# A change to a kernel

A Trainium2 kernel in raw Bass. Each change is traced through the code before it is run; then its result is given, and at the end why.

## The inputs

From the reference program:

~~~python
kernel_name = 'mk_seq_postln_d2_jaxref_r8_83b263'
~~~

The reference program's inputs, by name, type and shape:

~~~text
L0_attn_x: float32 [8, 512, 128]
L0_attn_w_in: float32 [384, 128]
L0_attn_b_in: float32 [384]
L0_attn_w_out: float32 [128, 128]
L0_attn_b_out: float32 [128]
L0_ffn_wq: float32 [128, 128]
L0_ffn_wk: float32 [128, 128]
L0_ffn_wv: float32 [128, 128]
L0_ffn_wp: float32 [128, 128]
L0_ffn_wo: float32 [128, 128]
L0_ffn_ln1_g: float32 [128]
L0_ffn_ln1_b: float32 [128]
L0_ffn_ln2_g: float32 [128]
L0_ffn_ln2_b: float32 [128]
L0_ffn_sel_w: float32 [128, 32]
L0_ffn_keys: float32 [32, 128, 128]
L0_ffn_values: float32 [32, 128, 128]
L1_attn_W_in: float32 [128, 684]
L1_attn_W_out: float32 [256, 128]
L1_attn_dt_bias: float32 [4]
L1_attn_D_param: float32 [4]
L1_attn_Bn_g: float32 [64]
L1_attn_Bn_b: float32 [64]
L1_attn_Cn_g: float32 [64]
L1_attn_Cn_b: float32 [64]
L1_ffn_wqkv: float32 [2, 128, 1536]
L1_ffn_q_scale: float32 [2, 64]
L1_ffn_k_scale: float32 [2, 64]
L1_ffn_wo: float32 [2, 512, 128]
L1_ffn_ln_g: float32 [2, 128]
L1_ffn_ln_b: float32 [2, 128]
L1_ffn_w1: float32 [2, 128, 682]
L1_ffn_b1: float32 [2, 682]
L1_ffn_w2: float32 [2, 341, 128]
L1_ffn_b2: float32 [2, 128]
~~~

## The kernel

This version passes the check below. Parts that the changes do not touch are left out, as marked.

~~~python
from contextlib import ExitStack
import numpy as np
import concourse.bass as bass
from concourse import mybir
ALU = mybir.AluOpType
# ... lines 6 to 11 stand in the diff
NB = 8
T = 512
NT = T // P
EPS = 1e-5
class NormSems:
    def __init__(self, sem, name):
        self.y = sem(f"{name}_y_ready")
        self.mean = sem(f"{name}_mean_ready")
        self.cent = sem(f"{name}_centred")
        self.sq = sem(f"{name}_squared")
# ... lines 22 to 30 left out
def norm_act(nc, act, s, n, cent, sq, var_ps, eps):
# ... lines 32 to 34 left out
    nc.scalar.activation(var_ps, var_ps, ACT.Ln, bias=eps).then_inc(s.log, 1)
    act.wait_ge(s.log, n)
    nc.scalar.activation(var_ps, var_ps, ACT.Exp, scale=-0.5).then_inc(s.rstd, 1)
def norm_dve(nc, dve, s, n, y, cent, mean_ps, var_ps, out):
    dve.wait_ge(s.mean, n)
    nc.vector.tensor_tensor(cent, y, mean_ps, ALU.subtract).then_inc(s.cent, 1)
    dve.wait_ge(s.rstd, n)
    nc.vector.tensor_tensor(out, cent, var_ps, ALU.mult).then_inc(s.out, 1)
class Core:
# ... lines 44 to 50 stand in the diff
        self.ones = self.sb("ones_mean", [P, P])
        self.eps = self.sb("eps", [P, 1])
        self.ident = self.sb("ident", [P, P])
    def sb(self, name, shape, dt=F32):
        return self.ctx.enter_context(self.nc.sbuf_tensor(name, shape, dt))
class Phase:
    def __init__(self, core, ctx):
        self.nc, self.ctx, self.sems = core.nc, ctx, []
        ctx.callback(self.clear)
    def sb(self, name, shape, dt=F32):
        return self.ctx.enter_context(self.nc.sbuf_tensor(name, shape, dt))
    def sem(self, name):
        s = self.nc.alloc_semaphore(name)
        self.sems.append(s)
        return s
    def clear(self):
        nums = sorted(s.num for s in self.sems)
        with self.nc.Block() as block:
            @block.sync
            def _(sp):
                at = 0
                while at < len(nums):
# ... lines 73 to 76 left out
                    at = end + 1
        for s in self.sems:
            self.nc.release_semaphore(s)
def phase_first_attention(c, d):
    nc = c.nc
    with ExitStack() as ctx:
        ph = Phase(c, ctx)
        wv = ph.sb("wv0", [P, P])
        wo = ph.sb("wo0", [P, P])
# ... lines 86 to 93 left out
        v_ready, v_biased, o_ready = ph.sem("p1_v"), ph.sem("p1_v_biased"), ph.sem("p1_o")
        na, nb_ = NormSems(ph.sem, "p1a"), NormSems(ph.sem, "p1b")
        affine = ph.sem("p1_affine")
        v_ps, o_ps, mean_ps, var_ps = (c.bank[i] for i in range(4))
        N_LOADS = 8
        with nc.Block() as block:
# ... lines 100 to 124 left out
            def _(act):
# ... lines 126 to 128 left out
                with act.Fori(0, NB) as b:
                    act.wait_ge(v_ready, b + 1)
                    nc.scalar.activation(v_sb[:], v_ps[:], ACT.Identity, bias=bias_v).then_inc(v_biased, 1)
# ... lines 132 to 134 left out
            def _(dve):
                dve.wait_ge(loaded, 16 * N_LOADS)
                with dve.Fori(0, NB) as b:
                    dve.wait_ge(o_ready, b + 1)
# ... lines 139 to 143 left out
                    nc.vector.tensor_scalar(c.resid[:, b], y[:], 1.0, None, ALU.mult).then_inc(nb_.y, 1)
                    norm_dve(nc, dve, nb_, b + 1, y[:], cent[:], mean_ps[:], var_ps[:], cent[:])
                    dve.wait_ge(nb_.out, b + 1)
# ... lines 147 to 154 stand in the diff
    SCALE = 8.0 ** -0.5
    with ExitStack() as ctx:
        ph = Phase(c, ctx)
        cos_q = ph.sb("cos_q", [P, T])
# ... lines 159 to 220 stand in the diff
                with sp.Fori(0, TURNS // 2 - 1) as i:
                    for p in range(2):
                        t = 2 * i + p
                        sp.wait_ge(turned, HG * (t + 1))
                        load_w(t + 2, p)
                        sp.wait_ge(o_ready, t + 1)
                        load_wo(t + 2, p)
                sp.wait_ge(turned, HG * (TURNS - 1))
# ... lines 229 to 342 stand in the diff
                    step(2 * i + 1, i, 1, i + 1)
            @block.scalar
# ... lines 345 to 374 stand in the diff
                    step(2 * i, 0)
                    step(2 * i + 1, 1)
            @block.vector
            def _(dve):
                dve.wait_ge(tables, 16 * N_TABLES)
# ... lines 380 to 433 stand in the diff
                    step(2 * i + 1, i // 2, 1)
def phase_norm(c, name):
    nc = c.nc
    with ExitStack() as ctx:
        ph = Phase(c, ctx)
# ... lines 439 to 441 left out
        with nc.Block() as block:
            @block.tensor
            def _(pe):
                with pe.Fori(0, NB // 2) as i:
                    for p in range(2):
                        pe.wait_ge(s[p].y, i + 1)
                        nc.tensor.matmul(c.bank[p][:], c.ones[:], c.resid[:, 2 * i + p], start=True, stop=True).then_inc(s[p].mean, 1)
# ... lines 449 to 475 left out
NE = 32
TOP = 4
def gates_of_batches(c, d, ph, gate_parts):
# ... lines 479 to 496 left out
    rest = ph.sb("gate_rest", [NE, T])
    mid = ph.sb("gate_mid", [NE, T], BF16)
    high = ph.sb("gate_high", [NE, T], BF16)
    loaded, set_up = ph.sem("p3_loaded"), ph.sem("p3_set_up")
    ln = NormSems(ph.sem, "p3n")
    x2_ready, logits, exped = ph.sem("p3_x2"), ph.sem("p3_logits"), ph.sem("p3_exped")
# ... lines 503 to 542 left out
                def then(ins):
                    steps[0] += 1
                    ins.then_inc(chain, 1)
                    dve.wait_ge(chain, DVE_STEPS * b + steps[0])
# ... lines 547 to 587 left out
    keys = [ph.sb(f"keys{p}", [P, P]) for p in range(2)]
# ... lines 589 to 596 left out
    added = ph.sem("p3_added")
    h_ps, g_ps, v_ps = c.bank[0:2], c.bank[2:4], c.bank[4:6]
# ... lines 599 to 648 left out
def phase_experts(c, d):
    with ExitStack() as ctx:
        ph = Phase(c, ctx)
        gate_parts = ph.sb("gate_parts", [3 * NE, NB, T], BF16)
        gates_of_batches(c, d, ph, gate_parts)
        experts(c, d, ph, gate_parts)
    phase_norm(c, "ffn0_norm")
NH = 4
DS = 64
NR = NB * NH
DI = NH * DS
# ... lines 660 to 667 left out
    bias = ph.sb("dt_bias", [NR, 1])
    absd, absa = ph.sb("ss_absd", [NR, T]), ph.sb("ss_absa", [NR, T])
    one = ph.sb("ss_one", [NR, T])
    m, sp, trap, w1, w2, decay, nadt, cc, n1 = (ph.sb(f"ss_{n}", [NR, T]) for n in (
        "max0", "softplus_a", "trap", "w1", "w2", "decay", "neg_adt", "c", "n1"))
    loaded, set_up = ph.sem("p4_loaded"), ph.sem("p4_set_up")
# ... lines 674 to 677 left out
    dt_ps, a_ps, trap_ps = (c.bank[i][0:NR, :] for i in range(3))
# ... lines 679 to 702 left out
            def then(ins):
                steps[0] += 1
                ins.then_inc(act_chain, 1)
                act.wait_ge(act_chain, steps[0])
# ... lines 707 to 721 left out
            def then(ins):
                steps[0] += 1
                ins.then_inc(dve_chain, 1)
                dve.wait_ge(dve_chain, steps[0])
# ... lines 726 to 758 left out
    loaded, set_up, here = ph.sem("p4a_loaded"), ph.sem("p4a_set_up"), ph.sem("p4a_here")
    projected, copied = ph.sem("p4a_projected"), ph.sem("p4a_copied")
    chain = ph.sem("p4a_chain")
    reduced, turned = ph.sem("p4a_reduced"), ph.sem("p4a_sines")
# ... lines 763 to 800 left out
                def then(ins):
                    steps[0] += 1
                    ins.then_inc(chain, 1)
                    dve.wait_ge(chain, STEPS * b + steps[0] + 1)
# ... lines 805 to 816 left out
def state_space_outputs(c, d, ph, ncs, cols, cos, sin):
# ... lines 818 to 827 left out
    xs = ph.sb("ss_x", [P, T])
# ... lines 829 to 839 left out
    OFF = [0, 512, 896, 1152]
    WID = [512 - P * j for j in range(NT)]
# ... lines 842 to 849 left out
    v_ready, swapped, rotated = ph.sem("p4b_v"), ph.sem("p4b_swapped"), ph.sem("p4b_rotated")
# ... lines 851 to 854 left out
    y_ready, yg_ready, ygt_ready, ygt_copied, o_ready = (ph.sem(f"p4b_{n}") for n in ("y", "yg", "ygt", "ygt_copied", "o"))
# ... lines 856 to 858 left out
    bank = c.bank
# ... lines 860 to 955 left out
                def then(ins):
                    steps[0] += 1
                    ins.then_inc(chain, 1)
                    dve.wait_ge(chain, STEPS * b + steps[0])
# ... lines 960 to 1010 left out
def phase_state_space(c, d):
    with ExitStack() as ctx:
        ph = Phase(c, ctx)
        dt, ncs = ph.sb("ss_dt", [NR, T]), ph.sb("ss_ncs", [NR, T])
        cols = ph.sb("ss_cols", [P, 3, NT, NR])
        cos, sin = ph.sb("ss_cos", [P, NB, T]), ph.sb("ss_sin", [P, NB, T])
        with ExitStack() as inner:
            state_space_rows(c, d, Phase(c, inner), dt, ncs, cols)
        with ExitStack() as inner:
            state_space_angles(c, d, Phase(c, inner), dt, cos, sin)
        with ExitStack() as inner:
            state_space_outputs(c, d, Phase(c, inner), ncs, cols, cos, sin)
    phase_norm(c, "ss_norm")
DEPTH = 2
LH = 8
LD = 64
INNER = LH * LD
HID = 341
HC = [(0, 128), (128, 128), (256, HID - 256)]
UNITS = 2 * NT
KW = LD + P
# ... lines 1032 to 1046 left out
    bank = c.bank
    hx, sq, rinv, th, tsum, v, vh, p, ptb, pta, negmax, psum, prec, o, ot, ssm = (ph.b[n] for n in (
        "hx", "sq", "rinv", "th", "tsum", "v", "vh", "p", "ptb", "pta", "negmax", "psum", "prec", "o", "ot", "ssm"))
# ... lines 1050 to 1084 left out
                    nc.tensor.matmul(bank[4 + j % 2][:], hx[:, P * j:P * j + P], w.v[:], start=True, stop=True).then_inc(s["v_ready"], 1)
                pe.wait_ge(s["added"], n)
                def project(m):
                    q, mm = m % 2, m // 2
                    pe.wait_ge(s["halves"], 8 * (n - 1) + m - 1 + 2)
                    cols = slice(P * mm, P * mm + P)
                    nc.tensor.matmul(bank[2 * q][:], w.qk[:, q, cols], hx[:], start=True, stop=True)
                    nc.tensor.matmul(bank[2 * q + 1][:], w.qk_half[:, q, cols], hx[:], start=True, stop=True).then_inc(s["projected"], 1)
# ... lines 1093 to 1102 left out
                def scores(u):
                    j, hg = divmod(u, 2)
                    lo = LD if j == 0 else 0
                    if u == 0:
                        pe.wait_ge(s["qk_done"], 8 * n)
                    for k in range(2):
                        ps = score[u % 2][k]
                        for e in range(2):
                            h = head_of(hg, 2 * k + e)
                            rows = slice(LD * (h % 2), LD * (h % 2) + LD)
                            dst = ps[:, 256 * e + lo:256 * e + KW]
                            nc.tensor.matmul(dst, identb[:], masks[:, lo:KW], start=True, stop=False)
                            last = nc.tensor.matmul(dst, qf[rows, h // 2, P * j:P * j + P],
                                                    kf[rows, h // 2, P * j - LD + lo:P * j + P], start=False, stop=True)
                    last.then_inc(s["scored"], 1)
                def turn(u):
                    j = u // 2
                    pe.wait_ge(s["exped"], UNITS * (n - 1) + u + 1)
                    for hh in range(4):
                        last = nc.tensor.transpose(bank[4][:, P * hh:P * hh + P], p[u % 2][:, hh, LD:KW], c.ident[:])
                    if j:
                        for hh in range(4):
                            last = nc.tensor.transpose(bank[5][0:LD, P * hh:P * hh + P], p[u % 2][:, hh, 0:LD], c.ident[:])
                    last.then_inc(s["p_turned"], 1)
# ... lines 1127 to 1186 left out
                def exps(u):
                    j = u // 2
                    lo = LD if j == 0 else 0
                    act.wait_ge(s["negmax"], UNITS * (n - 1) + u + 1)
                    for hh in range(4):
                        ps = score[u % 2][hh // 2][:, 256 * (hh % 2) + lo:256 * (hh % 2) + KW]
                        last = nc.scalar.activation(p[u % 2][:, hh, lo:KW], ps, ACT.Exp, bias=negmax[u % 2][:, hh:hh + 1],
                                                    accum_out=psum[:, j % 2, head_of(u % 2, hh):head_of(u % 2, hh) + 1])
                    last.then_inc(s["exped"], 1)
# ... lines 1196 to 1222 left out
                    nc.vector.tensor_tensor(th[q][:, 1], bank[2 * q + 1][:], tab[:, 2 * q + 1], ALU.mult).then_inc(s["halves"], 1)
# ... lines 1224 to 1260 left out
                nc.vector.tensor_tensor(c.resid[:, b], c.resid[:, b], bank[7][:], ALU.add).then_inc(s["added"], 1)
# ... lines 1262 to 1314 left out
def local_feed_forward(c, ph, w, l):
# ... lines 1316 to 1318 left out
    a_ps, g_ps, o_ps = (c.bank[0], c.bank[1]), (c.bank[2], c.bank[3]), (c.bank[4], c.bank[5])
    STEPS = 6
    with nc.Block() as block:
# ... lines 1322 to 1356 left out
        def _(dve):
            with dve.Fori(0, NB // 2) as i:
# ... lines 1359 to 1364 left out
                for k in range(STEPS):
                    ch = k % 3
                    rows = HC[ch][1]
# ... lines 1368 to 1374 left out
def phase_local(c, d):
    nc = c.nc
    with ExitStack() as ctx:
        ph = Phase(c, ctx)
        w = LocalWeights(ph)
        tables = ph.sb("l_tables", [P, 4, T])
# ... lines 1381 to 1384 left out
        ph.b = dict(
# ... lines 1386 to 1392 left out
            psum=ph.sb("l_psum", [P, 2, LH]), prec=ph.sb("l_prec", [P, LH]), o=ph.sb("l_o", [P, INNER]),
            ot=ph.sb("l_ot", [P, NT, T]), ny=[ph.sb(f"l_ny{k}", [P, T]) for k in range(2)],
            gel=[ph.sb(f"l_gel{k}", [P, T]) for k in range(2)], hid=[ph.sb(f"l_hid{k}", [P, T]) for k in range(3)])
        ph.s = {n: ph.sem(f"p5_{n}") for n in (
            "loaded", "w_here", "hx_here", "tables_done", "v_ready", "v_copied", "projected", "squared", "ss", "ss_read",
            "ss_log", "rinv", "halves", "summed", "qk_done", "scored", "negmax", "exped", "p_turned", "ptb_copied",
            "pta_copied", "weighed", "prec", "o_normed", "o_turned", "ot_copied", "o_ready", "added",
            "up", "gelu", "gated", "down", "f_added")}
        ph.norms = [NormSems(ph.sem, f"p5n{p}") for p in range(2)]
        s = ph.s
        with nc.Block() as block:
# ... lines 1404 to 1414 left out
            def _(dve):
                dve.sem_inc(s["projected"], 1)
                dve.sem_inc(s["halves"], 2)
                dve.sem_inc(s["ss_read"], 2)
                dve.sem_inc(s["added"], 1)
                dve.sem_inc(s["gated"], 2)
                dve.sem_inc(s["f_added"], 2)
                for p in range(2):
                    dve.sem_inc(ph.norms[p].cent, 1)
                    dve.sem_inc(ph.norms[p].out, 1)
# ... lines 1425 to 1428 left out
def phase_local_attention(c, d):
    nc = c.nc
    with ExitStack() as ctx:
        with nc.Block() as block:
            @block.gpsimd
            def _(pool):
                nc.gpsimd.tensor_copy(c.outer[:], c.resid[:])
        phase_local(c, d)
        with nc.Block() as block:
            @block.vector
            def _(dve):
# ... lines 1440 to 1452 stand in the diff
    w_in = i["L0_attn_w_in"].reshape(16, 3, 8, P)
    b_in = i["L0_attn_b_in"].reshape(16, 3, 8)
    d["wv0"] = w_in[:, 2].reshape(P, P).T
    d["bv0"] = b_in[:, 2].reshape(P, 1)
    d["wo0"] = i["L0_attn_w_out"].T
    d["bo0"] = i["L0_attn_b_out"].reshape(P, 1)
    d["ln1_g"] = i["L0_ffn_ln1_g"].reshape(P, 1)
    d["ln1_b"] = i["L0_ffn_ln1_b"].reshape(P, 1)
# ... lines 1461 to 1473 stand in the diff
    sin, cos = np.sin(angle).astype(np.float32), np.cos(angle).astype(np.float32)
# ... lines 1475 to 1488 stand in the diff
    d["ln2_b"] = i["L0_ffn_ln2_b"].reshape(P, 1)
    d["sel_w"] = i["L0_ffn_sel_w"]
    d["keys"] = i["L0_ffn_keys"]
    d["values"] = i["L0_ffn_values"]
    pick_expert = np.zeros((NE, 3, NE, P), mybir.dt.np(BF16))
# ... lines 1494 to 1497 left out
    at = np.cumsum([0, DI, DI, DS, DS, NH, NH, NH, DS // 2])
    z, x, bp, cp, dd_dt, dd_a, trap, ang = (w[:, at[n]:at[n + 1]] for n in range(8))
    w_rows = np.zeros((P, 3, NB, NB, NH), np.float32)
    for q, part in enumerate((dd_dt, dd_a, trap)):
# ... lines 1502 to 1528 left out
    halves = lambda a: a.reshape(DEPTH, -1, LH, 2, LD // 2)[:, :, :, ::-1].reshape(DEPTH, -1, INNER)
# ... lines 1530 to 1543 left out
    for ch, (at, rows) in enumerate(HC):
# ... lines 1545 to 1548 left out
    half = np.arange(0, LD, 2, dtype=np.float32)
# ... lines 1550 to 1552 left out
    scale = base[:, None] ** ((t[None, :] - T // 2) / (LD // 2))
    cos, sin = np.cos(freq[:, None] * t), np.sin(freq[:, None] * t)
    tables = np.zeros((P, 4, T), np.float32)
    for k, f in enumerate((scale, 1.0 / scale)):
        tables[:, 2 * k] = np.tile(cos * f, (4, 1))
        tables[:, 2 * k + 1] = np.concatenate([-sin * f, sin * f, -sin * f, sin * f])
    d["l_tables"] = tables
# ... lines 1560 to 1562 left out
    d["l_ones_blk"] = np.kron(np.eye(2, dtype=np.float32), np.ones((LD, LD), np.float32))
    return d
def build(nc, d, out):
    with ExitStack() as ctx:
        c = Core(nc, ctx)
        phase_first_attention(c, d)
        phase_relative_attention(c, d)
        phase_experts(c, d)
        phase_state_space(c, d)
        phase_local_attention(c, d)
        store(c, out)
def store(c, out):
    nc = c.nc
    with ExitStack() as ctx:
        stored = Phase(c, ctx).sem("stored")
        with nc.Block() as block:
            @block.sync
            def _(sp):
                sp.dma_start(out.rearrange("b p t -> p b t"), c.resid[:]).then_inc(stored, 16)
# ... lines 1582 to 1598 left out
~~~

## The check

Each version is built for the chip and then run in the instruction-level simulator with its race detector on. The run must end, and the outputs must be finite and agree with the reference within bounds. A version can fail by a data race, a semaphore race, a deadlock, NaN or inf, wrong values, a read of memory that it has not written, or a refusal by the build. The simulator fills memory that was never written with NaN and refuses most reads of bytes that still belong to an earlier tile. The race detector takes semaphore waits and drains, with what follows from them, as order. Queue order serves between TensorE's matmuls and transposes, except in the row-tile case below; on another engine it does not order a compute instruction's write after an earlier compute instruction's read, whatever the distance. It also counts as data races, when nothing orders them, two engines on one PSUM bank and 32-partition quadrant, reads included; two matmuls from different row tiles of one tiling mode into one bank and quadrant; and two Pool instructions in which different Q7 cores both read or both write the same 16 partitions, the cores being counted from each operand's start partition. A wait on an engine's compute instruction covers its earlier compute instructions. Most reads of SBUF or PSUM bytes last written under another tensor's name are refused, padding included.

## Change 1, to the kernel above

~~~diff
--- before.py
+++ after.py
@@ -6,6 +6,7 @@
 ACT = mybir.ActivationFunctionType
 F32 = mybir.dt.float32
 BF16 = mybir.dt.bfloat16
+F16 = mybir.dt.float16
 LN_EXP = "natural_log_exp_and_others"
 AX_X = mybir.AxisListType.X
 P = 128
@@ -44,7 +45,8 @@
     def __init__(self, nc, ctx):
         self.nc = nc
         self.ctx = ctx
-        self.bank = [ctx.enter_context(nc.psum_tensor(f"bank{i}", [P, 512], F32)) for i in range(8)]
+        self.psum = ctx.enter_context(nc.psum_tensor("psum", [P, 8, 512], F32))
+        self.bank = [self.psum[:, i] for i in range(8)]
         self.resid = self.sb("resid", [P, NB, T])
         self.normed = self.sb("normed", [P, NB, T])
         self.outer = self.sb("outer", [P, NB, T])
@@ -147,8 +149,11 @@
                     nc.vector.tensor_scalar(c.normed[:, b], cent[:], gain, shift, ALU.mult, ALU.add).then_inc(affine, 1)
 HG = 4
 TURNS = NB * 4
-W_Q, W_K, W_A, W_B = 0, P, 2 * P, 3 * P
-W_V = 4 * P
+HR = 64
+SLOT = 9
+Q_PART = (0, 0, 1, 0, 2, 1)
+K_PART = (0, 1, 0, 2, 0, 1)
+W_Q, W_K, W_V = 0, 2 * P, 4 * P
 W_COLS = 4 * P + 32
 def phase_relative_attention(c, d):
     nc = c.nc
@@ -159,62 +164,87 @@
         sin_q = ph.sb("sin_q", [P, T])
         angle_k = ph.sb("angle_k", [P, T])
         angle_kb = ph.sb("angle_kb", [P, T], BF16)
-        k_ones = ph.sb("k_ones", [P, 1])
+        part_vec = ph.sb("part_vec", [P, 5])
+        q_less_h, q_less_m, k_less_h, k_less_m, k_ones = (part_vec[:, n:n + 1] for n in range(5))
         pick_sum = ph.sb("pick_sum", [P, P])
+        wp_raw = ph.sb("wp_raw", [P, 4, 4 * P])
+        wp_h = ph.sb("wp_h", [P, 4, 4 * P], BF16)
+        wp_parts = ph.sb("wp_parts", [P, 4, 4 * P], BF16)
         w = [ph.sb(f"w_group{p}", [P, W_COLS]) for p in range(2)]
+        wp = [ph.sb(f"wp_group{p}", [P, 4 * P], BF16) for p in range(2)]
         wo = [ph.sb(f"wo_group{p}", [P, P]) for p in range(2)]
         xs = [ph.sb(f"x_staged{p}", [P, T]) for p in range(2)]
-        q32 = [ph.sb(f"q32_{p}", [P, T]) for p in range(2)]
-        k32 = [ph.sb(f"k32_{p}", [P, T]) for p in range(2)]
-        qb = ph.sb("q_bf", [P, T], BF16)
-        kb = ph.sb("k_bf", [P, T], BF16)
-        vaug = [ph.sb(f"v_aug{p}", [P, NT, HG, 32]) for p in range(2)]
+        h6 = ph.sb("split_h", [P, 2, T], BF16)
+        rest = ph.sb("split_rest", [P, 2, T])
+        m6 = ph.sb("split_m", [P, 2, T], BF16)
+        qs = [ph.sb(f"q_parts{p}", [P, 2, T], BF16) for p in range(2)]
+        ks = [ph.sb(f"k_parts{p}", [P, 2, T], BF16) for p in range(2)]
+        v_rest = ph.sb("v_rest", [P, NT, HG, 8])
+        v_m = ph.sb("v_m", [P, NT, HG, 8], BF16)
+        v_h = ph.sb("v_h", [P, NT, HG, 8], BF16)
+        vaug = [ph.sb(f"v_aug{p}", [P, NT, HG, 32], BF16) for p in range(2)]
         half = ph.sb("turned_halves", [P, 2, 2, T])
         rot = [ph.sb(f"rot{p}", [P, HG, T]) for p in range(2)]
         rotb = ph.sb("rot_bf", [P, HG, T], BF16)
-        maxima = ph.sb("maxima", [P, NT, P])
-        probs = ph.sb("probs", [P, 2, NT, T])
+        mx = ph.sb("mx", [P, NT, HG])
+        mx_rest = ph.sb("mx_rest", [P, NT, HG])
+        mx_part = ph.sb("mx_part", [P, 2, NT, HG], BF16)
+        max_wide = ph.sb("max_wide", [P, NT, 2, 2, HR])
+        p32 = ph.sb("p32", [P, 4, T])
+        p_hi = ph.sb("p_hi", [P, 2, NT, T], F16)
+        p_lo = ph.sb("p_lo", [P, 2, NT, T], F16)
         av = ph.sb("av", [P, T])
         rden = ph.sb("rden", [P, T])
         avn = ph.sb("av_normed", [P, T])
         score_ps = c.bank[0:2]
         av_ps, a_ps, b_ps, misc_ps = c.bank[2], c.bank[3], c.bank[4], c.bank[5]
+        rough_ps = c.psum[:, 6:8]
         tables = ph.sem("p2_tables")
         set_up = ph.sem("p2_set_up")
+        wp_split = ph.sem("p2_wp_split")
         w_here = [ph.sem(f"p2_w_here{p}") for p in range(2)]
         wo_here = [ph.sem(f"p2_wo_here{p}") for p in range(2)]
-        q_ready, k_ready, v_ready = ph.sem("p2_q"), ph.sem("p2_k"), ph.sem("p2_v")
-        q_copied, k_copied, v_copied = ph.sem("p2_q_copied"), ph.sem("p2_k_copied"), ph.sem("p2_v_copied")
+        qk_ready = ph.sem("p2_qk_ready")
+        v_ready = ph.sem("p2_v")
+        h_done, rest_done, m_done = ph.sem("p2_h_done"), ph.sem("p2_rest_done"), ph.sem("p2_m_done")
+        parts_done = ph.sem("p2_parts_done")
+        v_chain, v_done = ph.sem("p2_v_chain"), ph.sem("p2_v_done")
         turned = ph.sem("p2_turned")
         halves = ph.sem("p2_halves")
         rot_ready = ph.sem("p2_rot")
         rotb_ready = ph.sem("p2_rotb")
         rough = ph.sem("p2_rough")
         maxed = ph.sem("p2_maxed")
+        mx_chain, mx_wide = ph.sem("p2_mx_chain"), ph.sem("p2_mx_wide")
         max_turned = ph.sem("p2_max_turned")
         q_final = ph.sem("p2_q_final")
         scored = ph.sem("p2_scored")
         exped = ph.sem("p2_exped")
+        hi_done, lo_done = ph.sem("p2_hi_done"), ph.sem("p2_lo_done")
         av_ready, av_copied = ph.sem("p2_av"), ph.sem("p2_av_copied")
-        den_ready, den_inv = ph.sem("p2_den"), ph.sem("p2_den_inv")
+        den_ready, den_log, den_inv = ph.sem("p2_den"), ph.sem("p2_den_log"), ph.sem("p2_den_inv")
         avn_ready, o_ready = ph.sem("p2_avn"), ph.sem("p2_o")
         added = ph.sem("p2_added")
-        N_TABLES = 7
+        N_TABLES = 8
+        MX_STEPS = 4
         with nc.Block() as block:
             @block.sync
             def _(sp):
                 sp.dma_start(cos_q[:], d["rel_cos"]).then_inc(tables, 16)
                 sp.dma_start(sin_q[:], d["rel_sin"]).then_inc(tables, 16)
                 sp.dma_start(angle_k[:], d["rel_angle"]).then_inc(tables, 16)
-                sp.dma_start(k_ones[:], d["rel_k_ones"]).then_inc(tables, 16)
+                sp.dma_start(part_vec[:], d["rel_part_vec"]).then_inc(tables, 16)
                 sp.dma_start(pick_sum[:], d["rel_pick_sum"]).then_inc(tables, 16)
+                sp.dma_start(wp_raw[:], d["rel_wp"]).then_inc(tables, 16)
                 sp.dma_start(vaug[0][:], d["rel_v_aug"]).then_inc(tables, 16)
                 sp.dma_start(vaug[1][:], d["rel_v_aug"]).then_inc(tables, 16)
                 def load_w(u, p):
                     sp.dma_start(w[p][:], d["rel_w"][u % 4]).then_inc(w_here[p], 16)
                     sp.dma_start(xs[p][:], c.normed[:, (u // 4) % NB]).then_inc(w_here[p], 16)
+                    sp.dma_start(wp[p][:], wp_parts[:, u % 4]).then_inc(w_here[p], 16)
                 def load_wo(t, p):
                     sp.dma_start(wo[p][:], d["rel_wo"][t % 4]).then_inc(wo_here[p], 16)
+                sp.wait_ge(wp_split, 4)
                 for p in range(2):
                     load_w(p, p)
                     load_wo(p, p)
@@ -229,114 +259,134 @@
                 load_w(TURNS, 0)
             @block.gpsimd
             def _(pool):
-                nc.gpsimd.memset(maxima[:], 0.0).then_inc(set_up, 1)
-                def prepare(u, p):
-                    for r in range(HG):
-                        pool.wait_ge(halves, HG * u + r + 1)
-                        nc.gpsimd.tensor_tensor(rot[p][:, r], half[:, r % 2, 0], half[:, r % 2, 1],
-                                                ALU.add).then_inc(rot_ready, 1)
-                prepare(0, 0)
+                nc.gpsimd.memset(max_wide[:], 0.0).then_inc(set_up, 1)
+                pool.sem_inc(lo_done, 4)
+                def turn(u, p, r):
+                    pool.wait_ge(halves, HG * u + r + 1)
+                    nc.gpsimd.tensor_tensor(rot[p][:, r], half[:, r % 2, 0], half[:, r % 2, 1], ALU.add).then_inc(rot_ready, 1)
+                def low_parts(t, r):
+                    for j in range(NT):
+                        pool.wait_ge(hi_done, 16 * t + 4 * r + j + 1)
+                        nc.gpsimd.tensor_tensor(p_lo[:, r % 2, j], p32[:, j], p_hi[:, r % 2, j], ALU.subtract).then_inc(lo_done, 1)
+                def step(t, p):
+                    u, n = t + 1, 1 - p
+                    low_parts(t, 0)
+                    low_parts(t, 1)
+                    turn(u, n, 0)
+                    turn(u, n, 1)
+                    low_parts(t, 2)
+                    turn(u, n, 2)
+                    turn(u, n, 3)
+                    low_parts(t, 3)
+                for r in range(HG):
+                    turn(0, 0, r)
                 with pool.Fori(0, TURNS // 2) as i:
-                    prepare(2 * i + 1, 1)
-                    prepare(2 * i + 2, 0)
+                    step(2 * i, 0)
+                    step(2 * i + 1, 1)
             @block.tensor
             def _(pe):
                 pe.wait_ge(tables, 16 * N_TABLES)
                 pe.wait_ge(set_up, 2)
-                def project(u, i, p):
-                    pe.wait_ge(w_here[p], 32 * (i + 1))
-                    wp = w[p]
-                    nc.tensor.matmul(a_ps[:], wp[:, W_Q:W_Q + P], xs[p][:], start=True, stop=True).then_inc(q_ready, 1)
-                    nc.tensor.matmul(b_ps[:], wp[:, W_K:W_K + P], xs[p][:], start=True, stop=True).then_inc(k_ready, 1)
+                def rows_of(r):
+                    return slice(HR * (r % 2), HR * (r % 2) + HR)
+                def project_q(u, i, p):
+                    pe.wait_ge(w_here[p], 48 * (i + 1))
                     if not isinstance(u, int):
-                        pe.wait_ge(q_final, u)
+                        pe.wait_ge(q_final, 2 * u)
+                    for tt, ps in enumerate((a_ps, b_ps)):
+                        nc.tensor.matmul(ps, w[p][:, W_Q + P * tt:W_Q + P * tt + P], xs[p][:], start=True, stop=True).then_inc(qk_ready, 1)
+                def project_kv(u, p):
+                    for tt, ps in enumerate((a_ps, b_ps)):
+                        pe.wait_ge(rest_done, 4 * u + tt + 1)
+                        nc.tensor.matmul(ps, w[p][:, W_K + P * tt:W_K + P * tt + P], xs[p][:], start=True, stop=True).then_inc(qk_ready, 1)
                     for j in range(NT):
                         last = nc.tensor.matmul(misc_ps[:, 32 * j:32 * j + 32], xs[p][:, P * j:P * j + P],
-                                                wp[:, W_V:W_V + 32], start=True, stop=True)
+                                                w[p][:, W_V:W_V + 32], start=True, stop=True)
                     last.then_inc(v_ready, 1)
                 def turn(u, p, r):
-                    rows = slice(32 * r, 32 * r + 32)
                     if r == 0:
-                        pe.wait_ge(q_copied, 2 * u + 2)
-                        pe.wait_ge(k_copied, 2 * u + 2)
+                        pe.wait_ge(parts_done, 4 * u + 4)
                     else:
                         pe.wait_ge(halves, HG * u + r)
-                    nc.tensor.matmul(a_ps[:], w[p][rows, W_A:W_A + P], q32[p][rows, :], start=True, stop=True)
-                    nc.tensor.matmul(b_ps[:], w[p][rows, W_B:W_B + P], q32[p][rows, :], start=True, stop=True).then_inc(turned, 1)
-                def rough_scores(u, r, h):
-                    rows = slice(32 * r, 32 * r + 32)
+                    for n, ps in enumerate((a_ps, b_ps)):
+                        at = 2 * P * (r // 2) + P * n
+                        last = nc.tensor.matmul(ps, wp[p][rows_of(r), at:at + P], qs[p][rows_of(r), r // 2], start=True, stop=True)
+                    last.then_inc(turned, 1)
+                def rough_scores(u, p, r, h):
                     pe.wait_ge(rotb_ready, HG * u + r + 1)
                     pe.wait_ge(maxed, 8 * u + 2 * r + h + 1)
                     for k in range(2):
                         q_tile = slice(P * (2 * h + k), P * (2 * h + k) + P)
-                        bank = c.bank[6 + k]
-                        nc.tensor.matmul(bank[:], rotb[:, r, q_tile], angle_kb[:], start=True, stop=False)
-                        last = nc.tensor.matmul(bank[:], qb[rows, q_tile], kb[rows, :], start=False, stop=True)
+                        nc.tensor.matmul(rough_ps[:, k], rotb[:, r, q_tile], angle_kb[:], start=True, stop=False)
+                        last = nc.tensor.matmul(rough_ps[:, k], qs[p][rows_of(r), r // 2, q_tile], ks[p][rows_of(r), r // 2],
+                                                start=False, stop=True)
                     last.then_inc(rough, 1)
                 def turn_maxima(u):
-                    pe.wait_ge(maxed, 8 * u + 9)
-                    pe.wait_ge(v_copied, u + 1)
-                    for k in range(NT):
-                        last = nc.tensor.transpose(misc_ps[:, P * k:P * k + P], maxima[:, k], c.ident[:])
+                    pe.wait_ge(mx_wide, u + 1)
+                    for tt, ps in enumerate((misc_ps, a_ps)):
+                        for k in range(NT):
+                            last = nc.tensor.transpose(ps[:, P * k:P * k + P], max_wide[:, k, tt].rearrange("p a b -> p (a b)"), c.ident[:])
                     last.then_inc(max_turned, 1)
                 def scores(t, p, r):
-                    rows = slice(32 * r, 32 * r + 32)
                     if r == 0:
-                        pe.wait_ge(q_final, t + 1)
+                        pe.wait_ge(q_final, 2 * t + 2)
                         pe.wait_ge(rot_ready, HG * (t + 1))
                     for j in range(NT):
                         keys = slice(P * j, P * j + P)
                         pe.wait_ge(exped, 16 * t + 4 * r + j + 1)
-                        bank = score_ps[j % 2]
-                        nc.tensor.matmul(bank[:], angle_k[:, keys], rot[p][:, r], start=True, stop=False)
-                        nc.tensor.matmul(bank[:], k32[p][rows, keys], q32[p][rows, :], start=False, stop=True).then_inc(scored, 1)
+                        ps = score_ps[j % 2]
+                        nc.tensor.matmul(ps, angle_k[:, keys], rot[p][:, r], start=True, stop=False)
+                        nc.tensor.matmul(ps, ks[p][rows_of(r), r // 2, keys], qs[p][rows_of(r), r // 2], start=False, stop=True).then_inc(scored, 1)
                 def weigh_v(t, p, r):
                     if r == 0:
                         pe.wait_ge(added, t + 1)
-                    pe.wait_ge(exped, 16 * t + 4 * r + 4 + 2)
+                    pe.wait_ge(lo_done, 16 * t + 4 * r + 4 + 4)
                     for j in range(NT):
-                        last = nc.tensor.matmul(av_ps[32 * r:32 * r + 32, :], vaug[p][:, j, r], probs[:, r % 2, j],
-                                                start=(j == 0), stop=(j == NT - 1))
+                        for part in (p_hi, p_lo):
+                            last = nc.tensor.matmul(av_ps[32 * r:32 * r + 32, :], vaug[p][:, j, r], part[:, r % 2, j],
+                                                    start=(j == 0 and part is p_hi), stop=(j == NT - 1 and part is p_lo))
                     if r == HG - 1:
                         last.then_inc(av_ready, 1)
                 def denominators(t):
                     pe.wait_ge(av_copied, t + 1)
-                    nc.tensor.matmul(av_ps[:], pick_sum[:], av[:], start=True, stop=True).then_inc(den_ready, 1)
+                    nc.tensor.matmul(av_ps, pick_sum[:], av[:], start=True, stop=True).then_inc(den_ready, 1)
                 def project_out(t, i, p):
                     pe.wait_ge(wo_here[p], 16 * (i + 1))
                     pe.wait_ge(avn_ready, t + 1)
-                    nc.tensor.matmul(av_ps[:], wo[p][:], avn[:], start=True, stop=True).then_inc(o_ready, 1)
+                    nc.tensor.matmul(av_ps, wo[p][:], avn[:], start=True, stop=True).then_inc(o_ready, 1)
                 def step(t, i, p, i_next):
                     u, n = t + 1, 1 - p
-                    project(u, i_next, n)
+                    project_q(u, i_next, n)
                     scores(t, p, 0)
+                    project_kv(u, n)
+                    scores(t, p, 1)
                     turn(u, n, 0)
-                    scores(t, p, 1)
                     weigh_v(t, p, 0)
                     turn(u, n, 1)
-                    rough_scores(u, 0, 0)
+                    rough_scores(u, n, 0, 0)
                     scores(t, p, 2)
-                    rough_scores(u, 0, 1)
+                    rough_scores(u, n, 0, 1)
+                    turn(u, n, 2)
+                    rough_scores(u, n, 1, 0)
                     weigh_v(t, p, 1)
-                    turn(u, n, 2)
-                    rough_scores(u, 1, 0)
+                    turn(u, n, 3)
+                    rough_scores(u, n, 1, 1)
                     scores(t, p, 3)
-                    rough_scores(u, 1, 1)
+                    rough_scores(u, n, 2, 0)
                     weigh_v(t, p, 2)
-                    turn(u, n, 3)
-                    rough_scores(u, 2, 0)
+                    rough_scores(u, n, 2, 1)
+                    rough_scores(u, n, 3, 0)
                     weigh_v(t, p, 3)
-                    rough_scores(u, 2, 1)
+                    rough_scores(u, n, 3, 1)
                     denominators(t)
-                    rough_scores(u, 3, 0)
+                    turn_maxima(u)
                     project_out(t, i, p)
-                    rough_scores(u, 3, 1)
-                    turn_maxima(u)
-                project(0, 0, 0)
+                project_q(0, 0, 0)
+                project_kv(0, 0)
                 for r in range(HG):
                     turn(0, 0, r)
-                    rough_scores(0, r, 0)
-                    rough_scores(0, r, 1)
+                    rough_scores(0, 0, r, 0)
+                    rough_scores(0, 0, r, 1)
                 turn_maxima(0)
                 with pe.Fori(0, TURNS // 2) as i:
                     step(2 * i, i, 0, i)
@@ -345,30 +395,48 @@
             def _(act):
                 act.wait_ge(tables, 16 * N_TABLES)
                 nc.scalar.activation(angle_kb[:], angle_k[:], ACT.Copy).then_inc(set_up, 1)
+                nc.scalar.activation(wp_h[:], wp_raw[:], ACT.Copy).then_inc(wp_split, 1)
+                act.wait_ge(wp_split, 2)
+                nc.scalar.activation(wp_h[:], wp_raw[:], ACT.Copy).then_inc(wp_split, 1)
                 act.sem_inc(exped, 2)
-                def copy_qk(u, p):
-                    act.wait_ge(q_ready, u + 1)
-                    nc.scalar.activation(q32[p][:], a_ps[:], ACT.Copy).then_inc(q_copied, 1)
-                    nc.scalar.activation(qb[:], a_ps[:], ACT.Copy).then_inc(q_copied, 1)
-                    act.wait_ge(k_ready, u + 1)
-                    nc.scalar.activation(k32[p][:], b_ps[:], ACT.Identity, bias=k_ones[:]).then_inc(k_copied, 1)
-                    nc.scalar.activation(kb[:], b_ps[:], ACT.Copy).then_inc(k_copied, 1)
+                def split(u, k):
+                    for tt, ps in enumerate((a_ps, b_ps)):
+                        act.wait_ge(qk_ready, 4 * u + 2 * k + tt + 1)
+                        if k == 0:
+                            nc.scalar.activation(h6[:, tt], ps, ACT.Copy).then_inc(h_done, 1)
+                        else:
+                            nc.scalar.activation(h6[:, tt], ps, ACT.Identity, bias=k_ones).then_inc(h_done, 1)
+                    for tt in range(2):
+                        act.wait_ge(rest_done, 4 * u + 2 * k + tt + 1)
+                        nc.scalar.activation(m6[:, tt], rest[:, tt], ACT.Copy).then_inc(m_done, 1)
                 def narrow(u, p, r):
                     act.wait_ge(rot_ready, HG * u + r + 1)
                     nc.scalar.activation(rotb[:, r], rot[p][:, r], ACT.Copy).then_inc(rotb_ready, 1)
                 def exps(t, r):
                     for j in range(NT):
                         act.wait_ge(scored, 16 * t + 4 * r + j + 1)
-                        nc.scalar.activation(probs[:, r % 2, j], score_ps[j % 2][:], ACT.Exp, scale=SCALE).then_inc(exped, 1)
+                        act.wait_ge(lo_done, 16 * t + 4 * r + j + 1)
+                        nc.scalar.activation(p32[:, j], score_ps[j % 2], ACT.Exp, scale=SCALE).then_inc(exped, 1)
                 def step(t, p):
                     u, n = t + 1, 1 - p
-                    copy_qk(u, n)
-                    for r in range(HG):
-                        exps(t, r)
-                        narrow(u, n, r)
+                    split(u, 0)
+                    exps(t, 0)
+                    split(u, 1)
+                    exps(t, 1)
+                    narrow(u, n, 0)
+                    exps(t, 2)
+                    narrow(u, n, 1)
+                    narrow(u, n, 2)
+                    exps(t, 3)
+                    narrow(u, n, 3)
                     act.wait_ge(av_ready, t + 1)
-                    nc.scalar.activation(av[:], av_ps[:], ACT.Copy).then_inc(av_copied, 1)
-                copy_qk(0, 0)
+                    nc.scalar.activation(av[:], av_ps, ACT.Copy).then_inc(av_copied, 1)
+                    act.wait_ge(den_ready, t + 1)
+                    nc.scalar.activation(rden[:], av_ps, ACT.Ln).then_inc(den_log, 1)
+                    act.wait_ge(den_log, t + 1)
+                    nc.scalar.activation(rden[:], rden[:], ACT.Exp, scale=-1.0).then_inc(den_inv, 1)
+                split(0, 0)
+                split(0, 1)
                 for r in range(HG):
                     narrow(0, 0, r)
                 with act.Fori(0, TURNS // 2) as i:
@@ -380,54 +448,112 @@
                 dve.wait_ge(set_up, 2)
                 dve.sem_inc(maxed, 1)
                 dve.sem_inc(added, 1)
-                def copy_v(u, p):
+                dve.wait_ge(wp_split, 1)
+                nc.vector.scalar_tensor_tensor(out=wp_raw[:], in0=wp_h[:], scalar=k_less_h, in1=wp_raw[:],
+                                               op0=ALU.mult, op1=ALU.add).then_inc(wp_split, 1)
+                dve.wait_ge(wp_split, 3)
+                nc.vector.scalar_tensor_tensor(out=wp_parts[:], in0=wp_h[:], scalar=k_less_m, in1=wp_raw[:],
+                                               op0=ALU.mult, op1=ALU.add).then_inc(wp_split, 1)
+                def parts(u, p, k):
+                    dst, less_h, less_m = (qs, q_less_h, q_less_m) if k == 0 else (ks, k_less_h, k_less_m)
+                    for tt, ps in enumerate((a_ps, b_ps)):
+                        dve.wait_ge(h_done, 4 * u + 2 * k + tt + 1)
+                        if k or not isinstance(u, int):
+                            dve.wait_ge(parts_done, 4 * u + 2 * k + tt - 1)
+                        nc.vector.scalar_tensor_tensor(out=rest[:, tt], in0=h6[:, tt], scalar=less_h, in1=ps,
+                                                       op0=ALU.mult, op1=ALU.add).then_inc(rest_done, 1)
+                    for tt in range(2):
+                        dve.wait_ge(m_done, 4 * u + 2 * k + tt + 1)
+                        nc.vector.scalar_tensor_tensor(out=dst[p][:, tt], in0=m6[:, tt], scalar=less_m, in1=rest[:, tt],
+                                                       op0=ALU.mult, op1=ALU.add).then_inc(parts_done, 1)
+                def v_parts(u, p):
+                    v_ps = misc_ps[:, 0:P].rearrange("p (j r e) -> p j r e", j=NT, r=HG)
                     dve.wait_ge(v_ready, u + 1)
-                    nc.vector.tensor_scalar(vaug[p][:, :, :, 0:8],
-                                            misc_ps[:, 0:P].rearrange("p (j r e) -> p j r e", j=NT, r=HG),
-                                            1.0, None, ALU.mult).then_inc(v_copied, 1)
+                    if not isinstance(u, int):
+                        dve.wait_ge(v_done, 2 * u)
+                    nc.vector.tensor_scalar(v_h[:], v_ps, 1.0, None, ALU.mult).then_inc(v_chain, 1)
+                    dve.wait_ge(v_chain, 3 * u + 1)
+                    nc.vector.tensor_scalar(vaug[p][:, :, :, 0:8], v_h[:], 1.0, None, ALU.mult)
+                    nc.vector.tensor_tensor(v_rest[:], v_h[:], v_ps, ALU.subtract).then_inc(v_chain, 1)
+                    dve.wait_ge(v_chain, 3 * u + 2)
+                    nc.vector.tensor_scalar(v_m[:], v_rest[:], -1.0, None, ALU.mult).then_inc(v_chain, 1)
+                    dve.wait_ge(v_chain, 3 * u + 3)
+                    nc.vector.tensor_scalar(vaug[p][:, :, :, 9:17], v_m[:], 1.0, None, ALU.mult)
+                    nc.vector.tensor_tensor(v_rest[:], v_rest[:], v_m[:], ALU.add).then_inc(v_done, 1)
+                    dve.wait_ge(v_done, 2 * u + 1)
+                    nc.vector.tensor_scalar(vaug[p][:, :, :, 18:26], v_rest[:], -1.0, None, ALU.mult).then_inc(v_done, 1)
                 def turn(u, r):
                     dve.wait_ge(turned, HG * u + r + 1)
                     if r >= 2:
                         dve.wait_ge(rot_ready, HG * u + r - 1)
-                    nc.vector.tensor_tensor(half[:, r % 2, 0], a_ps[:], cos_q[:], ALU.mult)
-                    nc.vector.tensor_tensor(half[:, r % 2, 1], b_ps[:], sin_q[:], ALU.mult).then_inc(halves, 1)
+                    nc.vector.tensor_tensor(half[:, r % 2, 0], a_ps, cos_q[:], ALU.mult)
+                    nc.vector.tensor_tensor(half[:, r % 2, 1], b_ps, sin_q[:], ALU.mult).then_inc(halves, 1)
                 def maximum(u, r, h):
                     dve.wait_ge(rough, 8 * u + 2 * r + h + 1)
-                    for k in range(2):
-                        last = nc.vector.tensor_reduce(maxima[:, 2 * h + k, 32 * r:32 * r + 1], c.bank[6 + k][:], AX_X, ALU.max)
-                    last.then_inc(maxed, 1)
+                    nc.vector.tensor_reduce(mx[:, 2 * h:2 * h + 2, r:r + 1], rough_ps, AX_X, ALU.max).then_inc(maxed, 1)
+                def spread_maxima(u):
+                    def then(k, ins):
+                        ins.then_inc(mx_chain, 1)
+                        dve.wait_ge(mx_chain, MX_STEPS * u + k)
+                    def wide(s):
+                        return max_wide[:, :, :, :, SLOT * s + 8]
+                    def heads(a):
+                        return a.rearrange("p j (t r) -> p j t r", t=2)
+                    dve.wait_ge(maxed, 8 * u + 9)
+                    then(1, nc.vector.tensor_scalar(mx_part[:, 0], mx[:], 1.0, None, ALU.mult))
+                    nc.vector.tensor_scalar(wide(0), heads(mx_part[:, 0]), 1.0, None, ALU.mult)
+                    then(2, nc.vector.tensor_tensor(mx_rest[:], mx[:], mx_part[:, 0], ALU.subtract))
+                    then(3, nc.vector.tensor_scalar(mx_part[:, 1], mx_rest[:], 1.0, None, ALU.mult))
+                    nc.vector.tensor_scalar(wide(1), heads(mx_part[:, 1]), 1.0, None, ALU.mult)
+                    then(4, nc.vector.tensor_tensor(mx_part[:, 0], mx_rest[:], mx_part[:, 1], ALU.subtract))
+                    nc.vector.tensor_scalar(wide(2), heads(mx_part[:, 0]), 1.0, None, ALU.mult).then_inc(mx_wide, 1)
                 def finish_q(u, p):
                     dve.wait_ge(max_turned, u + 1)
-                    nc.vector.tensor_tensor(q32[p][:], q32[p][:], misc_ps[:], ALU.subtract).then_inc(q_final, 1)
+                    for tt, ps in enumerate((misc_ps, a_ps)):
+                        nc.vector.tensor_tensor(qs[p][:, tt], qs[p][:, tt], ps, ALU.subtract).then_inc(q_final, 1)
+                def high_parts(t, r):
+                    for j in range(NT):
+                        dve.wait_ge(exped, 16 * t + 4 * r + j + 1 + 2)
+                        nc.vector.tensor_scalar(p_hi[:, r % 2, j], p32[:, j], 1.0, None, ALU.mult).then_inc(hi_done, 1)
                 def normalise(t):
-                    dve.wait_ge(den_ready, t + 1)
-                    nc.vector.reciprocal(rden[:], av_ps[:]).then_inc(den_inv, 1)
                     dve.wait_ge(den_inv, t + 1)
                     nc.vector.tensor_tensor(avn[:], av[:], rden[:], ALU.mult).then_inc(avn_ready, 1)
                 def add(t, b):
                     dve.wait_ge(o_ready, t + 1)
-                    nc.vector.tensor_tensor(c.resid[:, b], c.resid[:, b], av_ps[:], ALU.add).then_inc(added, 1)
+                    nc.vector.tensor_tensor(c.resid[:, b], c.resid[:, b], av_ps, ALU.add).then_inc(added, 1)
                 def step(t, b, p):
                     u, n = t + 1, 1 - p
-                    copy_v(u, n)
+                    parts(u, n, 0)
+                    high_parts(t, 0)
+                    parts(u, n, 1)
+                    v_parts(u, n)
+                    high_parts(t, 1)
                     turn(u, 0)
                     turn(u, 1)
-                    for r in range(2):
-                        maximum(u, r, 0)
-                        maximum(u, r, 1)
-                        turn(u, r + 2)
+                    maximum(u, 0, 0)
+                    high_parts(t, 2)
+                    maximum(u, 0, 1)
+                    turn(u, 2)
+                    maximum(u, 1, 0)
+                    turn(u, 3)
+                    maximum(u, 1, 1)
+                    high_parts(t, 3)
                     maximum(u, 2, 0)
                     maximum(u, 2, 1)
+                    maximum(u, 3, 0)
+                    maximum(u, 3, 1)
+                    spread_maxima(u)
                     normalise(t)
-                    maximum(u, 3, 0)
+                    finish_q(u, n)
                     add(t, b)
-                    maximum(u, 3, 1)
-                    finish_q(u, n)
-                copy_v(0, 0)
+                parts(0, 0, 0)
+                parts(0, 0, 1)
+                v_parts(0, 0)
                 for r in range(HG):
                     turn(0, r)
                     maximum(0, r, 0)
                     maximum(0, r, 1)
+                spread_maxima(0)
                 finish_q(0, 0)
                 with dve.Fori(0, TURNS // 2) as i:
                     step(2 * i, i // 2, 0)
@@ -1440,13 +1566,12 @@
                 for b in range(NB):
                     nc.vector.tensor_tensor(c.resid[:, b], c.resid[:, b], c.outer[:, b], ALU.add)
     phase_norm(c, "last_norm")
-def rel_heads_padded(w):
-    out = np.zeros((4, P, P), w.dtype)
-    for g in range(4):
-        for r in range(4):
-            h = 4 * g + r
-            out[g, :, 32 * r + 1:32 * r + 9] = w[:, 8 * h:8 * h + 8]
-    return out
+def in_slots(w):
+    heads = w.reshape(P, 4, 2, 2, 8).transpose(1, 2, 0, 3, 4)
+    out = np.zeros((4, 2, P, 2, HR), w.dtype)
+    for s in range(len(Q_PART)):
+        out[..., SLOT * s:SLOT * s + 8] = heads
+    return out.reshape(4, 2, P, P)
 def lay_out(i):
     d = {}
     d["x"] = i["L0_attn_x"].transpose(0, 2, 1)
@@ -1461,13 +1586,14 @@
     d["ident"] = np.eye(P, dtype=np.float32)
     wp = i["L0_ffn_wp"]
     swapped = np.concatenate([wp[64:], wp[:64]], axis=0)
-    q_pad, k_pad = rel_heads_padded(i["L0_ffn_wq"]), rel_heads_padded(i["L0_ffn_wk"])
-    a_pad = rel_heads_padded(wp).transpose(0, 2, 1)
-    b_pad = rel_heads_padded(swapped).transpose(0, 2, 1)
+    flat = lambda a: a.transpose(0, 2, 1, 3).reshape(4, P, 2 * P)
     wv = i["L0_ffn_wv"].reshape(P, 4, 32).transpose(1, 0, 2)
-    d["rel_w"] = np.concatenate([q_pad, k_pad, a_pad, b_pad, wv], axis=2)
+    d["rel_w"] = np.concatenate([flat(in_slots(i["L0_ffn_wq"])), flat(in_slots(i["L0_ffn_wk"])), wv], axis=2)
+    ab = np.stack([in_slots(wp), in_slots(swapped)], axis=2)
+    d["rel_wp"] = ab.transpose(4, 0, 1, 2, 3).reshape(P, 4, 4 * P)
     wo = np.zeros((4, 4, 32, P), np.float32)
-    wo[:, :, 0:8] = i["L0_ffn_wo"].reshape(4, 4, 8, P)
+    for part in range(3):
+        wo[:, :, SLOT * part:SLOT * part + 8] = i["L0_ffn_wo"].reshape(4, 4, 8, P)
     d["rel_wo"] = wo.reshape(4, P, P)
     freq = (1.0 / 10000.0 ** (np.arange(0, P, 2, dtype=np.float32) / np.float32(P))).astype(np.float32)
     angle = freq.astype(np.float64)[:, None] * np.arange(T)[None, :]
@@ -1475,14 +1601,22 @@
     d["rel_cos"] = np.concatenate([cos, cos])
     d["rel_sin"] = np.concatenate([sin, -sin])
     d["rel_angle"] = np.concatenate([sin, cos])
-    k_ones = np.zeros((P, 1), np.float32)
-    k_ones[0::32] = 1.0
-    d["rel_k_ones"] = k_ones
+    part_vec = np.zeros((2, HR, 5), np.float32)
+    for s, (qp, kp) in enumerate(zip(Q_PART, K_PART)):
+        rows = slice(SLOT * s, SLOT * s + 8)
+        part_vec[:, rows, 0] = -float(qp > 0)
+        part_vec[:, rows, 1] = -float(qp > 1)
+        part_vec[:, rows, 2] = -float(kp > 0)
+        part_vec[:, rows, 3] = -float(kp > 1)
+        if s < 3:
+            part_vec[:, SLOT * s + 8, 2] = 1.0
+            part_vec[:, SLOT * s + 8, 4] = 1.0
+    d["rel_part_vec"] = part_vec.reshape(P, 5)
     pick = np.zeros((4, 32, 4, 32), np.float32)
     for r in range(4):
         pick[r, 8, r, :] = 1.0
     d["rel_pick_sum"] = pick.reshape(P, P)
-    v_aug = np.zeros((P, NT, 4, 32), np.float32)
+    v_aug = np.zeros((P, NT, 4, 32), mybir.dt.np(BF16))
     v_aug[..., 8] = 1.0
     d["rel_v_aug"] = v_aug
     d["ln2_g"] = i["L0_ffn_ln2_g"].reshape(P, 1)
~~~

### Trace

1. The hunks, in order.
   - New `F16`.
   - One `psum` tensor [P,8,512]; `bank[i]` becomes a view of it.
   - New constants HR=64, SLOT=9, Q_PART and K_PART; W_V stays 512 and W_COLS 544.
   - New buffers part_vec, wp_*, h6/rest/m6, qs/ks, v_*, mx*, max_wide, p32, p_hi/p_lo; new semaphores.
   - SP: eight tables, three DMAs per `load_w`, a wait on `wp_split`.
   - Pool: `low_parts` added. PE: projection split in two, 64-row tiles, transposes into misc_ps and a_ps. ACT: `split`, Ln/Exp denominators. DVE: `parts`, `v_parts`, `spread_maxima`, `high_parts`.
   - Host layout: `in_slots`, `rel_wp`, `rel_part_vec`, `rel_wo`, bf16 `rel_v_aug`.

2. Space. Core holds about 49 KiB (three 16 KiB arrays plus ones, ident, eps). The phase holds about 115 KiB: wp_* 16, half 8, rot 16, p32/p_hi/p_lo 24, and smaller ones. The total is near 165 KiB, well under 208. PSUM is exactly 16 KiB per partition, and each `bank[i]` is one 2 KiB bank.

3. Tables and setup. The DMAs on `tables` are cos, sin, angle, part_vec, pick_sum, wp_raw and two vaug: eight, matching N_TABLES. `set_up` reaches 2 from the memset and `angle_kb`. `wp_split`: ACT writes wp_h (1), DVE updates wp_raw (2), ACT waits 2 and rewrites wp_h (3), DVE waits 3 and writes wp_parts (4), SP waits 4. Each reuse of wp_h and wp_raw has its wait.

4. Weights in flight. `load_w` gives 48 per slot; `pe.wait_ge(w_here[p], 48 * (i + 1))`. Step 2i uses slot 1 with i, step 2i+1 uses slot 0 with i+1. Is wp[p] overwritten while `turn` reads it? The refill waits `turned >= HG*(t+1)`, which is incremented by the last matmul of turn(t,3), after all projections of t. The last load, u=TURNS into slot 0, waits HG*(TURNS-1). Ordered.

5. Split arithmetic. For a q slot of part 0, less_h=less_m=0, so dst=bf16(q). Part 1: rest=q-h, dst=bf16(rest). Part 2: dst=rest-m. For k at rows 8, 17 and 26, ps is 0, h6=1, less_h=+1, rest=1, less_m=0, dst=1. The slot pairs are hh, hm, mh, hl, lh, mm, enough for near-fp32 products. In `rel_wp`, (rows, g, tt, n, P) matches `at = 2 * P * (r // 2) + P * n`, and head 4g+2tt+rr matches rows_of(r) with r//2. Values agree.

6. Reuse of h6, rest, m6. rest at (u,k,tt) waits `parts_done >= 4u+2k+tt-1`: for u=1, k=0, tt=0 that is 3, exactly the previous k=1, tt=0 consumer. m6 is rewritten only after the current `rest_done`, which follows that wait. h6 for k=1 follows `rest_done` through PE; for k=0 it follows q_final. No gap.

7. Banks a_ps and b_ps. project_q(u) waits q_final 2u; finish_q(u-1) brings it to 2u, so its a_ps read is over, and DVE's older b_ps reads too. project_kv waits rest_done 4u+1 and 4u+2. turn r=0 waits parts_done 4u+4. turn r>0 waits halves, so row tiles 0 and 64 never overlap in a_ps. turn_maxima waits `mx_wide`, issued by DVE after turn(u,3) and v_parts read a_ps and misc_ps. ACT reads a_ps before DVE does, through h_done. No collision.

8. Score and rough banks. Each group is a full K=128 matmul followed by a 64-row one, which are two tiling modes in queue order. The next group in that bank waits exped (start 2: index N needs N+1, hence index N-2 done) or maxed (start 1), so rows 0 and rows 64 are separated by a reader. The reduce over two banks has output [P,2,1]; the Trainium skill allows one instruction to read several PSUM banks.

9. Maxima. mx column r=2tt+rr goes to max_wide[j,tt,rr,SLOT*s+8]. Is mx_part[:,0] overwritten in step 4 while `wide(0)` reads it? The wait after step 2 covers that earlier DVE instruction. The next u's writes follow finish_q's max_turned wait, which follows mx_wide and the transposes. The memset supplies the zeros elsewhere.

10. v_parts. v_h is reused only after v_done 2u. v_rest = h-v = -rest, v_m=bf16(rest), v_rest+v_m=-l, and the last write negates it. Same-engine reads wait on v_chain or v_done. vaug[n]'s old reader weigh_v(t-1) finished before o_ready, which add(t-1) awaited.

11. Probabilities. p32[:, j] at index N waits lo_done N+1, with 4 preset: index N-4 is subtracted. Pool waits hi_done, so DVE's read is past too. p_hi[:, r%2] at r=2: does weigh_v(0) still read it? PE issues weigh_v(t,p,0) before scores 2, and matmuls complete in program order, so exped for r=2 implies it; likewise r=3 after weigh_v 1, and r=0,1 from the previous step. weigh_v waits 16t+4r+8, all four low parts.

12. Operand legality: bf16 vaug as stationary against fp16 p_hi/p_lo. Both are 16-bit inputs; the Trainium skill does not say whether they may be mixed, so no printed line shows a refusal. fp16 range holds, since the shift keeps exponentials near or below one.

13. Denominators. av_ps goes to ACT, then PE after av_copied, Ln after den_ready, Exp after den_log, DVE after den_inv, project_out after avn_ready, add after o_ready, next weigh_v after added. pick_sum fills all 128 rows with a positive sum, so Ln is finite. wo rows 0–7, 9–16, 18–25 match vaug's parts; row 8 stays zero.

14. Deadlock, a middle step t. ACT split(u,0) and DVE parts(u,0) alternate; scores 0 feeds exps 0, high_parts 0, low_parts 0. project_kv needs only parts 0. split(u,1) and parts 1 finish, v_parts has v_ready from before scores 1. exps 1 needs low_parts 0. DVE turn 0 and 1 follow high_parts 1; Pool's turns follow low_parts 1; narrow 0 lets rough(0,0) run; maximum(0,0) precedes high_parts 2. PE's scores 2 precedes rough(0,1), and ACT's exps 2 follows narrow 0 only. turn 2, narrow 1, rough(1,0), turn 3 and rough(1,1) have their maxima before high_parts 3. narrow 2 needs low_parts 2 and Pool turn 2, both available before exps 3. Then scores 3, exps 3, low_parts 3, narrow 3 and the last roughs; av copy, denominators, turn_maxima, normalise, finish_q, project_out, add. No cycle. Prologue: Pool performs four turns, maxed starts at 1, and PE, ACT and DVE match in order. The final step has u=32 loaded.

15. rot and rotb. Pool's write of rot[n] follows halves, thus add(t-1) and scores(t-1). rotb[:, r] is rewritten after rough(u-1), through the same chain. half for r>=2 waits rot_ready; for r<2 the earlier maxima imply it.

16. Every suspicion closed on a printed wait, except the mixed 16-bit matmul, on which nothing speaks. The riskiest new access is DVE overwriting p_hi under weigh_v; `dve.wait_ge(exped, 16 * t + 4 * r + j + 1 + 2)` closes it through PE order. The forecast is a pass, with residual risk of a build refusal.

Verdict before the run: it passes the check (chance of passing: 80 in 100).

### Result

The version passed the check.

## Why change 1 passed

A near version failed with a data race:

~~~text
RaceCondition: Single-core race (core 0)
WRITE(split_rest) without proper synchronization with prior op READ(split_rest) which is DVE instruction #69, but this WRITE is only synchronized with DVE instructions through #68.
[cut]
~~~

From that version to this one:

~~~diff
--- before.py
+++ after.py
@@ -15,5 +15,4 @@
 NT = T // P
 EPS = 1e-5
-STOP = 2
 class NormSems:
     def __init__(self, sem, name):
@@ -228,5 +227,5 @@
         added = ph.sem("p2_added")
         N_TABLES = 8
-        MX_STEPS = 5
+        MX_STEPS = 4
         with nc.Block() as block:
             @block.sync
@@ -460,4 +459,6 @@
                     for tt, ps in enumerate((a_ps, b_ps)):
                         dve.wait_ge(h_done, 4 * u + 2 * k + tt + 1)
+                        if k or not isinstance(u, int):
+                            dve.wait_ge(parts_done, 4 * u + 2 * k + tt - 1)
                         nc.vector.scalar_tensor_tensor(out=rest[:, tt], in0=h6[:, tt], scalar=less_h, in1=ps,
                                                        op0=ALU.mult, op1=ALU.add).then_inc(rest_done, 1)
@@ -469,4 +470,6 @@
                     v_ps = misc_ps[:, 0:P].rearrange("p (j r e) -> p j r e", j=NT, r=HG)
                     dve.wait_ge(v_ready, u + 1)
+                    if not isinstance(u, int):
+                        dve.wait_ge(v_done, 2 * u)
                     nc.vector.tensor_scalar(v_h[:], v_ps, 1.0, None, ALU.mult).then_inc(v_chain, 1)
                     dve.wait_ge(v_chain, 3 * u + 1)
@@ -504,6 +507,5 @@
                     nc.vector.tensor_scalar(wide(1), heads(mx_part[:, 1]), 1.0, None, ALU.mult)
                     then(4, nc.vector.tensor_tensor(mx_part[:, 0], mx_rest[:], mx_part[:, 1], ALU.subtract))
-                    then(5, nc.vector.tensor_scalar(wide(2), heads(mx_part[:, 0]), 1.0, None, ALU.mult))
-                    nc.vector.tensor_scalar(mx_rest[:], mx[:], 1.0, None, ALU.mult).then_inc(mx_wide, 1)
+                    nc.vector.tensor_scalar(wide(2), heads(mx_part[:, 0]), 1.0, None, ALU.mult).then_inc(mx_wide, 1)
                 def finish_q(u, p):
                     dve.wait_ge(max_turned, u + 1)
@@ -1699,8 +1701,8 @@
         c = Core(nc, ctx)
         phase_first_attention(c, d)
-        if STOP >= 2: phase_relative_attention(c, d)
-        if STOP >= 3: phase_experts(c, d)
-        if STOP >= 4: phase_state_space(c, d)
-        if STOP >= 5: phase_local_attention(c, d)
+        phase_relative_attention(c, d)
+        phase_experts(c, d)
+        phase_state_space(c, d)
+        phase_local_attention(c, d)
         store(c, out)
 def store(c, out):
~~~

The easiest place to break is `parts`, where k = 1 refills `rest[:, tt]` after k = 0 consumed it on the same DVE queue. The check states that queue order there does not order a write after an earlier read.

The other waits fall short. `h_done` for k = 1 reaches back through PE and ACT to `rest_done`, hence to the two writes of `rest`. It does not reach the later `scalar_tensor_tensor` that reads `rest` into `dst`.

The near version's message fits: a WRITE of `split_rest` after a READ by DVE #69, with order only through #68. The message does not name the write. Likely #68 is the second `rest` write, #69 the first `dst` write, and the racing write `rest[:, 0]` at k = 1.

The passing version adds `dve.wait_ge(parts_done, 4 * u + 2 * k + tt - 1)`. At u = 0, k = 1 it asks for 1, then 2: exactly the two k = 0 reads. At u = 1, k = 0 it asks for 3 and 4, the two k = 1 reads of u = 0. At loop k = 0 the `q_final` chain already gives this order. `v_done >= 2 * u` similarly states an order the loop already has. The near version with only these waits added was not run. The rule comes from the check, and the message confirms it.

On a chip. No chip run of this version is shown, and a pass in the simulator leaves that open.

The trace in hindsight. The forecast was right. Step 6 decided it: it quotes the `parts_done` formula and recounts 3 for u = 1, k = 0, tt = 0 as the previous k = 1 reader. It did not work k = 1 by hand, the likely site of the near version's race, but its formula covers it, giving 1 and 2 at u = 0. Step 12 left one doubt, bf16 `vaug` against fp16 `p_hi` and `p_lo`; the result settles that the build accepts the mix. Step 16 named `p_hi` under `weigh_v` as riskiest; its wait does hold, through PE order.

To carry over. When one DVE scratch buffer is refilled within a chain across engines, check that a wait reaches the last DVE read of it, not merely the write that an earlier semaphore counts.
